# A change to a kernel

A Trainium2 kernel in raw Bass. Each change is traced through the code before it is run; then its result is given, and at the end why.

## The inputs

From the reference program:

~~~python
kernel_name = 'mk_audio_tower_d1_tok_audfeat256_r4_e2b839'
~~~

The reference program's inputs, by name, type and shape:

~~~text
x: float32 [64, 1, 10240]
L0_tok_conv0_w: float32 [128, 1, 10]
L0_tok_conv0_b: float32 [128]
L0_tok_conv1_w: float32 [128, 128, 8]
L0_tok_conv1_b: float32 [128]
L0_tok_conv2_w: float32 [128, 128, 4]
L0_tok_conv2_b: float32 [128]
L0_tok_conv3_w: float32 [128, 128, 4]
L0_tok_conv3_b: float32 [128]
L0_tok_n0_w: float32 [128]
L0_tok_n0_b: float32 [128]
L0_tok_n1_w: float32 [128]
L0_tok_n1_b: float32 [128]
L0_tok_n2_w: float32 [128]
L0_tok_n2_b: float32 [128]
L0_tok_n3_w: float32 [128]
L0_tok_n3_b: float32 [128]
L0_tok_n4_w: float32 [128]
L0_tok_n4_b: float32 [128]
L0_tok_mlp_w1: float32 [128, 512]
L0_tok_mlp_b1: float32 [512]
L0_tok_mlp_w2: float32 [512, 512]
L0_tok_mlp_b2: float32 [512]
L0_tok_mlp_w3: float32 [512, 1]
L0_tok_mlp_b3: float32 [1]
L0_attn_Wq: float32 [64, 64]
L0_attn_bq: float32 [64]
L0_attn_Wk: float32 [64, 64]
L0_attn_bk: float32 [64]
L0_attn_Wv: float32 [64, 64]
L0_attn_bv: float32 [64]
L0_ffn_route_id: int32 [64]
L0_ffn_Wi: float32 [128, 64]
L0_ffn_bi: float32 [128]
L0_ffn_Wr: float32 [2, 16, 128, 128]
L0_ffn_br: float32 [2, 16, 128]
L0_ffn_Ws: float32 [2, 1, 128, 128]
L0_ffn_bs: float32 [2, 1, 128]
L0_ffn_Wo: float32 [64, 128]
L0_ffn_bo: float32 [64]
~~~

## The kernel

This version passes the check below. Parts that the changes do not touch are left out, as marked.

~~~python
import math
from contextlib import ExitStack
import concourse.bass as bass
from concourse import mybir
F32 = mybir.dt.float32
F32R = mybir.dt.float32r
BF16 = mybir.dt.bfloat16
I32 = mybir.dt.int32
ALU = mybir.AluOpType
ACT = mybir.ActivationFunctionType
AX = mybir.AxisListType
P = 128
B = 64
L = 10240
EPS = 1e-5
# ... lines 16 to 19 left out
GS = 4
NG = B // GS
CHUNKS = 8
CH = T0 // CHUNKS
# ... lines 24 to 26 left out
NTAP = K0 + 1
# ... lines 28 to 44 left out
D = 64
# ... lines 46 to 64 left out
FULL = conv_tiles(LOOP_FROM)
FULLN = norm_tiles(LOOP_FROM)
def before(g, tiles, full_from):
    if isinstance(g, int):
        return sum(len(tiles(i)) for i in range(g))
# ... lines 70 to 72 left out
def norms_before(g):
    return before(g, norm_tiles, 3)
def until(eng, sem, count):
    if isinstance(count, int) and count <= 0:
        return
    eng.wait_ge(sem, count)
# ... lines 79 to 90 left out
def has(g, what):
    if not isinstance(g, int):
        return True
    return {"conv1": g < NG, "conv2": 0 <= g - 1 < NG, "conv3": 0 <= g - 2 < NG, "next": g + 1 < NG,
            "batch": 0 <= g - 1 and g <= LAST}[what]
def tiles_of(g, tiles, full):
    return tiles(g) if isinstance(g, int) else full
BASE = (("F", [P, B * T3], F32), ("cols", [P, NCOLS], F32), ("ident", [P, P], F32),
        ("bc", [P, 3], F32))
BOTH_FIRST = (("W1", [P, 2, DM], F32R), ("raw", [P, (KC + 1) * DM], F32), ("wc1", [P, 2, 8, P], F32R),
              ("R", [P, RSLOTS, T0], F32R))
CONV_FIRST = (("wc23", [P, 2, 8, P], F32R), ("W0", [P, P], F32R), ("selV", [P, 2, VROWS], F32),
              ("vs", [P, T1], F32), ("iv", [P, T1], F32), ("rs", [P, T1], F32), ("RB", [P, NWIDE, T1], F32))
# ... lines 104 to 107 left out
SETS = (("xs", [P, XW], F32), ("XT0", [P, 2, SBLK * P], F32), ("TG", [P, BLK, NTAP], F32),
        ("prod", [P, 2, STEP_T * K0], F32), ("red", [P, 2, STEP_T], F32), ("var0", [P, CH], F32), ("rstd0", [P, CH], F32))
SET_ROWS = (("S", [P, SR, 2, CH], F32R), ("ps", [P, 3, CH], F32))
PROLOGUE = (("S0", [P, SR0, 2, CH], F32R), ("Gs", [NTAP, NTAP], F32), ("c0", [P, NTAP], F32), ("c0c", [P, NTAP], F32),
# ... lines 112 to 131 left out
def buffers(nc, base):
    sb = {}
    def lay(at, table):
        for name, shape, dt in table:
            sb[name] = at.enter_context(nc.sbuf_tensor(name, shape, dt))
# ... lines 137 to 163 left out
def pull(steps, n):
    for _ in range(n):
        next(steps, None)
def audio_kernel(nc, a, out):
    with ExitStack() as ctx:
        sb = buffers(nc, ctx)
        bank = [ctx.enter_context(nc.psum_tensor(f"bank{i}", [P, 512], F32)) for i in range(8)]
# ... lines 171 to 217 left out
class Signals:
    def __init__(self, nc, ctx):
# ... lines 220 to 223 left out
        self.logits_in = [sem(f"logits_in{par}") for par in range(2)]
# ... lines 225 to 245 left out
        self.inv_ready = sem("inv_ready")
# ... lines 247 to 265 left out
        self.var_done = sem("var_done")
        self.vs_done = sem("vs_done")
        self.iv_done = sem("iv_done")
        self.rs_done = sem("rs_done")
        self.roots_out = sem("roots_out")
        self.wide_in = [sem(f"wide_in{i}") for i in range(NWIDE)]
        self.n_done = sem("n_done")
# ... lines 273 to 322 left out
def convolutions(nc, a, sb, s, bank):
    F, cols, ident, bc, W1, wc1, R, wc23 = sb["F"], sb["cols"], sb["ident"], sb["bc"], sb["W1"], sb["wc1"], sb["R"], sb["wc23"]
    W0, selV, RB, vs, iv, rs, A0 = sb["W0"], sb["selV"], sb["RB"], sb["vs"], sb["iv"], sb["rs"], sb["A0"]
    Y1, sq1, A1, A2, N, AF, Y23, sq23, xs, XT0 = sb["Y1"], sb["sq1"], sb["A1"], sb["A2"], sb["N"], sb["AF"], sb["Y23"], sb["sq23"], sb["xs"], sb["XT0"]
    TG, Gs, c0, c0c, onesC, prod, red, var0, rstd0 = sb["TG"], sb["Gs"], sb["c0"], sb["c0c"], sb["onesC"], sb["prod"], sb["red"], sb["var0"], sb["rstd0"]
# ... lines 328 to 331 left out
    quad_done, prod_done, red_done, var_ready, inv_ready = s.quad_done, s.prod_done, s.red_done, s.var_ready, s.inv_ready
# ... lines 333 to 335 left out
    conv3_done, y_done, var_done, vs_done, iv_done = s.conv3_done, s.y_done, s.var_done, s.vs_done, s.iv_done
    rs_done, roots_out, wide_in, n_done, relu_done = s.rs_done, s.roots_out, s.wide_in, s.n_done, s.relu_done
# ... lines 338 to 341 left out
    roots_of = nc.dram_tensor("roots", (2 * GS, T1), F32, kind="Internal").ap()
    P0, V = bank[0:2] + bank[5:7], bank[4]
    def sums_of(par, tile):
        return (Y1 if tile[0] == 1 else Y23)[:, par, row_of(tile) % ROW2, :]
    def squares_of(par, tile):
        at = square_of(tile, par)
# ... lines 348 to 350 left out
    def phases(k):
        return xs[:, k:k + STR0 * (CH - 1) + 1:STR0].rearrange("p (q r) -> p r q", r=4)
# ... lines 353 to 360 left out
    def rows_stored(eng, group):
        for m in range(NTAP * group, NTAP * (group + 1)):
            if m == NTAP * (group + 1) - 1 or row_out(m) not in [row_out(x) for x in range(m + 1, NTAP * (group + 1))]:
                eng.wait_ge(row_out(m), 16 * (row_times(m) + 1))
    def sync(sp):
        sp.dma_start(c0[:, :], a["c0"]).then_inc(c0_in, 16)
        x = a["xpad"]
        def load_x(group):
            if group:
                sp.wait_ge(scaled, NTAP * group)
            src = bass.AP(x.tensor, x.offset + group * SET * LPAD, [(LPAD, SET), (STR0 * CH, CHUNKS), (1, XW)])
# ... lines 372 to 380 left out
        def store(m):
            group, k = divmod(m, NTAP)
            sp.wait_ge(low_ready, m + 1)
            rows = scratch[k:2 * NTAP:NTAP, group * SET * T0:(group + 1) * SET * T0]
            sp.dma_start(rows.rearrange("i (p t) -> p i t", p=P), row_slot(m).bitcast(F32)).then_inc(row_out(m), 16)
        def roots_stored(g):
            sp.wait_ge(rs_done, g)
            for turn in range(2):
                sp.dma_start(roots_of[turn * GS:(turn + 1) * GS, :], rs[turn:P:VROWS, :]).then_inc(roots_out, 16)
        def wide(g, n, tile):
            at = norms_before(g) + n
            group, turn = lane_of(tile)
            if n == 0:
                sp.wait_ge(roots_out, 32 * g)
            until(sp, n_done, at - NWIDE + 1)
            src = bass.AP(roots_of.tensor, roots_of.offset + (turn * GS + group) * T1, [(0, P), (1, T1)])
# ... lines 397 to 400 left out
        def step(g, par):
            norms = list(enumerate(norm_tiles(g)))
            def rows(place):
                for m in rows_at(g, place):
                    store(m)
            def wides(first, end):
                for n, tile in norms[first:end]:
                    wide(g, n, tile)
            if g == NSETS * SET_GROUPS - SET_GROUPS:
                rows_stored(sp, NSETS - 1)
# ... lines 411 to 422 stand in the diff
            wides(5, 7)
            rows(4)
        each_iteration(sp, step)
    def gpsimd(pool):
        nc.gpsimd.memset(R[:, :, :].bitcast(F32), 1.0).then_inc(ones_out, 1)
        pool.wait_ge(ones_out, 1)
        def low(m):
# ... lines 430 to 453 left out
        def borders(g, n, tile):
# ... lines 455 to 458 left out
            buf, w, c = (A1, T2, slice(s, s + 1)) if level == 1 else (A2, T3, slice(2 * s, 2 * s + 2))
# ... lines 460 to 463 left out
        def step(g, par):
            norms = tiles_of(g, norm_tiles, FULLN)
            for m in rows_at(g, 0):
                low(m)
            if has(g, "conv1"):
                for t in range(3):
                    borders0(g * 4 + (t + 1), (t + 1) % 2)
                    for m in rows_at(g, t + 1):
                        low(m)
            for n in range(len(norms)):
                borders(g, n, norms[n])
            for m in rows_at(g, 4):
                low(m)
            if has(g, "next"):
                borders0(g * 4 + 4, 0)
        each_iteration(pool, step)
    def scalar(act, ahead_steps):
# ... lines 481 to 491 left out
        def turned_out(j):
            act.wait_ge(turned, j + 1)
            until(act, quad_done, j - 1)
            src = bank[j % 2] if j < NSTEP else bank[7]
            nc.scalar.activation(XT0[0:BW, j % 2, :], src[0:BW, 0:SBLK * P], ACT.Copy).then_inc(xt0_ready, 1)
        def high(m):
            act.wait_ge(scaled, m + 1)
            if row_times(m):
                act.wait_ge(row_out(m), 16 * row_times(m))
            nc.scalar.activation(row_slot(m)[:, 0, :], ps[:, m % 3, :], ACT.Copy).then_inc(high_ready, 1)
        def roots(group):
            act.wait_ge(inv_ready, group + 1)
            nc.scalar.activation(rstd0[:, :], var0[:, :], ACT.Sqrt).then_inc(rstd_ready, 1)
        for j in range(NSTEP):
            turned_out(j)
        roots(0)
        for m in range(NTAP):
            high(m)
        def relu0(clip, slot, r):
            act.wait_ge(conv0_done, clip * 4 + (r + 1))
            until(act, conv1_done, clip - 1)
            nc.scalar.activation(A0[:, slot, 0, r, 1:T1 + 1], P0[r][:, :], ACT.Relu).then_inc(h0_high, 1)
        def centre(g, par, n, tile):
            level, s = tile
            src = conv_bank(g, n)
            done, count = {1: (conv1_done, g * 4 + (s + 1)), 2: (conv2_done, (g - 1) * 2 + (s + 1)),
                           3: (conv3_done, g - 1)}[level]
            act.wait_ge(done, count)
            until(act, n_done, norms_before(g))
            bias = bc[:, level - 1:level]
            nc.scalar.activation(sums_of(par, tile), src[:, :], ACT.Identity, bias=bias)
            until(act, var_done, g - 1 if tile == (1, 0) else g)
            nc.scalar.activation(squares_of(par, tile), src[:, :], ACT.Square, bias=bias).then_inc(y_done, 1)
        def relu(g, par, n, tile):
            level, s = tile
            at = norms_before(g) + n
            slot = n % NRING
            act.wait_ge(n_done, at + 1)
# ... lines 530 to 532 left out
            elif level == 1:
# ... lines 534 to 538 left out
            if level != 3:
                until(act, al_done, splits_before(g) + max(n - NRING + 1, 0))
            nc.scalar.activation(dst, src, ACT.Relu, scale=cols[:, CG + level - 1:CG + level],
                                 bias=cols[:, CN + level - 1:CN + level]).then_inc(relu_done, 1)
        def w2_high_part(k):
            if k == 0:
                act.wait_ge(mlp_in, 32)
                act.wait_ge(conv0_done, (B - 1) * 4)
# ... lines 547 to 552 stand in the diff
        def step(g, par):
# ... lines 554 to 586 stand in the diff
            if conv1:
                ahead = [lambda r=r: relu0(g * 4 + 4, 0, r) for r in range(4)] if has(g, "next") else \
                    [lambda k=k: w2_high_part(k) for k in range(KC)]
            if conv1:
                order = relus[:4] + centres[:1] + ahead[:1] + relus[4:5] + ahead[1:2] + relus[5:6] + centres[1:2] \
                    + relus[6:] + ahead[2:] + centres[2:]
                if not has(g, "next"):
                    order = relus[:4] + centres[:1] + ahead[:2] + relus[4:5] + ahead[2:3] + relus[5:6] + ahead[3:] + relus[6:] \
                        + [gelu_ahead] + centres[1:2] + [gelu_ahead] + centres[2:3] + [gelu_ahead] + centres[3:] + [gelu_ahead]
            elif g == NG:
                order = [gelu_ahead] * 3 + relus[:5] + [gelu_ahead] + relus[5:] + centres + [gelu_ahead]
            elif g == NG + 1:
# ... lines 599 to 601 left out
            if step_at(g, 3):
                order.insert(min(2, len(relus)), lambda: turned_out(step_at(g, 3)))
            for work in order:
                work()
            for m in rows_at(g, 4):
                high(m)
        each_iteration(act, step)
    def vector(dve, ahead_steps):
        count = [0]
        def chain(ins):
            count[0] += 1
            ins.then_inc(wsetup, 1)
# ... lines 614 to 621 left out
        chain(nc.vector.tensor_reduce(w0m[:, 0:1], w0[:, 0, :], AX.X, ALU.add))
        chain(nc.vector.tensor_scalar(w0m[:, 1:2], w0m[:, 0:1], w0k[:, 0:1], 1.0 / P, ALU.mult, ALU.mult))
        chain(nc.vector.tensor_scalar(w0t[:, 0, :], w0[:, 0, :], w0m[:, 1:2], None, ALU.subtract))
        chain(nc.vector.tensor_tensor(w0t[:, 0, :], w0t[:, 0, :], w0[:, 1, :], ALU.mult))
        chain(nc.vector.tensor_copy(w0p[:, :], w0t[:, 0, :]))
        chain(nc.vector.tensor_tensor(w0t[:, 1, :], w0t[:, 0, :], w0p[:, :].bitcast(F32), ALU.subtract))
        chain(nc.vector.tensor_reduce(part0[:, 0:1], ident[0:RROWS, 2 * NTAP:TAPROWS], AX.X, ALU.add))
        chain(nc.vector.tensor_tensor(part0[:, 1:2], part0[:, 0:1], ident[0:RROWS, RROWS - 1:RROWS], ALU.add))
        chain(nc.vector.tensor_scalar(part0[:, 2:3], part0[:, 1:2], -1.0, 1.0, ALU.mult, ALU.add))
        chain(nc.vector.tensor_scalar(w0t[:, 0, :], w0p[:, :].bitcast(F32), part0[:, 2:3], None, ALU.mult))
        chain(nc.vector.memset(W0[:, :].bitcast(F32), 0.0))
        chain(nc.vector.scalar_tensor_tensor(W0[0:RROWS, :], w0t[:, 1, :], part0[:, 1:2], w0t[:, 0, :], ALU.mult, ALU.add))
        def quadratic(j):
            i, d = j % NSTEP, j % 2
            dve.wait_ge(quad_done, j + 1)
            z = quad_bank(j)[:, 0:STEP_T * NTAP].rearrange("p (t k) -> p t k", k=NTAP)
            nc.vector.tensor_tensor(prod[:, d, :].rearrange("p (t k) -> p t k", k=K0), z[:, :, 0:K0],
                                    patches(xs, i), ALU.mult).then_inc(prod_done, 1)
            dve.wait_ge(prod_done, j + 1)
            nc.vector.tensor_reduce(red[:, d, :], prod[:, d, :].rearrange("p (t k) -> p t k", k=K0), AX.X,
                                    ALU.add).then_inc(red_done, 1)
            dve.wait_ge(red_done, j + 1)
            nc.vector.tensor_tensor(var0[:, i * STEP_T:(i + 1) * STEP_T], red[:, d, :], z[:, :, K0], ALU.add)\
                .then_inc(var_ready, 1)
        def scale(m):
            k = m % NTAP
            if k == 0:
                dve.wait_ge(rstd_ready, m // NTAP + 1)
            if m >= 3:
                dve.wait_ge(low_ready, m - 2)
            o = ps[:, m % 3, :].rearrange("p (r q) -> p r q", r=4)
            rq = rstd0[:, :].rearrange("p (q r) -> p r q", r=4)
            if k < K0:
# ... lines 655 to 667 stand in the diff
        for turn in range(2):
            nc.vector.memset(selV[:, turn, turn:6:2], 1.0)
        dve.wait_ge(gram_steps, 4)
        nc.vector.tensor_tensor(bc[:, :], cols[:, CB:CB + 3], bank[4][:, 16:19], ALU.subtract).then_inc(psetup, 1)
        dve.wait_ge(w_in, 16)
        def split_taps(part, first):
# ... lines 674 to 684 stand in the diff
                                           A0[:, slot, 0, r, 1:T1 + 1].bitcast(F32), ALU.max, ALU.subtract)\
                .then_inc(h0_low, 1)
        def normalise(g, par, n, tile):
            at = norms_before(g) + n
            slot = n % NRING
            dve.wait_ge(wide_in[at % NWIDE], 16 * (at // NWIDE + 1))
            until(dve, relu_done, norms_before(g) + max(n - NRING + 1, 0))
            nc.vector.tensor_tensor(N[:, slot, :], RB[:, at % NWIDE, :], sums_of(1 - par, tile), ALU.mult)\
                .then_inc(n_done, 1)
        def split(g, par, n, tile):
            level, s = tile
            if level == 3:
                return
            at = norms_before(g) + n
            slot = n % NRING
            dve.wait_ge(relu_done, at + 1)
            if level == 1:
                src = AF[:, slot, :].rearrange("p (r q) -> p r q", r=2)
                hi, lo = (A1[:, part, :, s, 1:T2 + 1] for part in range(2))
                until(dve, conv2_done, (g - 1) * 2)
            else:
                src = AF[:, slot, :].rearrange("p (r s q) -> p r s q", r=2, s=2)
                hi, lo = (A2[:, part, :, 2 * s:2 * s + 2, 1:T3 + 1] for part in range(2))
                until(dve, conv3_done, g - 2)
            nc.vector.tensor_copy(hi, src).then_inc(ah_done, 1)
            dve.wait_ge(ah_done, splits_before(g) + n + 1)
            nc.vector.tensor_tensor(lo, src, hi.bitcast(F32), ALU.subtract).then_inc(al_done, 1)
        for r in range(4):
            low0(0, 0, r)
        def step(g, par):
# ... lines 715 to 722 stand in the diff
                for r in range(4):
                    low0(g * 4 + 1, 1, r)
                    if not has(g, "next"):
                        if r < 2:
# ... lines 727 to 781 stand in the diff
                nc.vector.tensor_copy(sb["W1"][:, 0], raw1).then_inc(s.w1_split, 1)
            else:
                dve.wait_ge(s.w1_split, 1)
                nc.vector.tensor_tensor(sb["W1"][:, 1], raw1, sb["W1"][:, 0].bitcast(F32), ALU.subtract).then_inc(s.w1_split, 1)
        def w2_low_part(k):
            dve.wait_ge(conv0_done, B * 4)
            dve.wait_ge(s.w2_high, k + 1)
            nc.vector.tensor_tensor(W2[:, 1, k, :], raw2[:, k, :], W2[:, 0, k, :].bitcast(F32), ALU.subtract)\
                .then_inc(s.w2_low, 1)
        each_iteration(dve, step)
    def tensor(pe, ahead_steps):
# ... lines 793 to 801 left out
        def turn(j):
            i, d = j % NSTEP, j % 2
            pe.wait_ge(x_in, 16 * (j // NSTEP + 1))
            until(pe, *((xt0_ready, j - 1) if j < NSTEP else (var_ready, j)))
            dst = bank[d] if j < NSTEP else bank[7]
            o = i * STEP_T * STR0
            for t in range(SBLK):
                mm = nc.tensor.transpose(dst[0:BW, t * P:(t + 1) * P],
                                         xs[:, o + t * BLK * STR0:o + t * BLK * STR0 + BW], ident[:, :])
            mm.then_inc(turned, 1)
        def quad(j):
            pe.wait_ge(xt0_ready, j + 1)
            if j < NSTEP:
                until(pe, var_ready, j - 1)
            for t in range(SBLK):
                c = slice(t * BLK * NTAP, (t + 1) * BLK * NTAP)
                mm = nc.tensor.matmul(quad_bank(j)[:, c], XT0[0:BW + 1, j % 2, t * P:(t + 1) * P],
                                      TG[0:BW + 1, :, :].rearrange("j t k -> j (t k)"), start=True, stop=True)
            mm.then_inc(quad_done, 1)
        turn(0)
        for j in range(NSTEP):
            if j + 1 < NSTEP:
                turn(j + 1)
            quad(j)
        def conv0(clip, r, slot):
# ... lines 827 to 829 left out
            until(pe, h0_low, at - 3)
            nc.tensor.matmul(P0[r][:, :], W0[:, :], R[:, slot, :].rearrange("p (e r q) -> p r e q", e=CHUNKS, r=4)[:, r], start=True, stop=True)\
                .then_inc(conv0_done, 1)
        def conv1(g, s, fill):
            clip = g * 4 + s
            until(pe, y_done, left_before(g, s))
# ... lines 836 to 838 left out
            for m, r in INNER_TAPS + BORDER_TAPS:
# ... lines 840 to 843 left out
                elif n == 12:
                    pe.wait_ge(h0_pads, clip * 4 + 4)
                for w, x in PASSES:
                    mm = nc.tensor.matmul(conv_bank(g, s)[:, :], wc1[:, w, tap, :], A0[:, s % 2, x, r, o:o + T1],
# ... lines 848 to 851 left out
                    elif n in fill:
                        fill[n]()
        def conv_small(g, level, s, fill, done):
# ... lines 855 to 859 left out
            until(pe, y_done, left_before(g, at))
# ... lines 861 to 863 left out
            cl = slice(2 * s, 2 * s + 2) if level == 2 else slice(0, 4)
            for m, psi in ((0, 0), (1, 1), (0, 1), (1, 0)):
# ... lines 866 to 869 left out
                for wp, x in PASSES:
                    mm = nc.tensor.matmul(dst[:, :], wc23[:, wp, first + tap, :], buf[:, x, psi, cl, o:o + w],
# ... lines 872 to 876 left out
        def conv2(g, s, fill):
            norms = tiles_of(g, norm_tiles, FULLN)
            conv_small(g, 2, s, fill, splits_before(g) + norms.index((1, 2 * s + 1)) + 1)
        def conv3(g, fill):
            norms = tiles_of(g, norm_tiles, FULLN)
            conv_small(g, 3, 0, fill, splits_before(g) + norms.index((2, 1)) + 1)
        def variances(g, par):
            tiles = tiles_of(g, conv_tiles, FULL)
            pe.wait_ge(y_done, convs_before(g + 1))
            until(pe, vs_done, g)
            begun = set()
            for tile in sorted(tiles, key=lambda t: lane_of(t)[1]):
                group, turn = lane_of(tile)
                last = tile == max((t for t in tiles if lane_of(t)[0] == group), key=lambda t: lane_of(t)[1])
                mm = nc.tensor.matmul(V[group * VROWS:(group + 1) * VROWS, :], selV[:, turn, :],
                                      squares_of(par, tile), start=group not in begun, stop=last)
                begun.add(group)
            mm.then_inc(var_done, 1)
        pe.wait_ge(psetup, 1)
        for r in range(4):
            conv0(0, r, 0)
        def step(g, par):
            tiles = tiles_of(g, conv_tiles, FULL)
            conv1_on = has(g, "conv1")
            def patch(r):
                if conv1_on and has(g, "next"):
# ... lines 903 to 923 stand in the diff
                conv1(g, 2, fills(2))
                conv1(g, 3, fills(3))
            if conv1_on and has(g, "next"):
                conv3(g, in_conv3) if has(g, "conv3") else [work() for work in in_conv3.values()]
                if has(g, "conv2"):
                    conv2(g, 0, in_conv2)
                    conv2(g, 1, {})
                else:
                    for work in in_conv2.values():
                        work()
            elif conv1_on:
                pull(ahead_steps, 2)
                conv3(g, {})
                conv2(g, 0, {})
                pull(ahead_steps, 1)
                conv2(g, 1, {})
                pull(ahead_steps, 1)
            elif g == NG:
                pull(ahead_steps, 4)
                conv3(g, {})
                pull(ahead_steps, 1)
                conv2(g, 0, {})
                conv2(g, 1, {})
            elif g == NG + 1:
                pull(ahead_steps, 4)
# ... lines 949 to 953 left out
def mlp_order(i):
    return [t for t in MLP_ORDER if t[0] == 2 or i + 1 < NG]
# ... lines 956 to 962 left out
MLP_CHUNKS = mlp_before(NG - 1) + KC
class Half:
    def __init__(self, nc, ctx, i):
        self.rows = slice(i * B // 2, (i + 1) * B // 2)
        self.groups = (i + 1) * NG // 2
        self.steps, self.turned, self.ready = (
            ctx.enter_context(nc.semaphore(f"{name}{i}")) for name in ("imp_steps", "cs_turned", "csT_ready"))
def importance_add(nc, dve, half, sb, s):
# ... lines 971 to 973 left out
    for par in range(2):
        dve.wait_ge(s.logits_in[par], 16 * KC * half.groups // 2)
    nc.vector.tensor_reduce(sb["impn"][r, :], sb["LG"][r, :, :].rearrange("b k t -> b t k"), AX.X, ALU.add).then_inc(half.steps, 1)
# ... lines 977 to 980 left out
def importance_cumulate(nc, dve, half, sb):
# ... lines 982 to 984 left out
    nc.vector.tensor_scalar(impn[r, :], imp[r, :], TEMP, None, ALU.add).then_inc(half.steps, 1)
    dve.wait_ge(half.steps, 5)
    nc.vector.tensor_reduce(isum[r, 0:1], impn[r, :], AX.X, ALU.add).then_inc(half.steps, 1)
    dve.wait_ge(half.steps, 6)
    nc.vector.reciprocal(isum[r, 1:2], isum[r, 0:1]).then_inc(half.steps, 1)
    dve.wait_ge(half.steps, 7)
    nc.vector.tensor_scalar(imp[r, :], impn[r, :], isum[r, 1:2], float(D), ALU.mult, ALU.mult).then_inc(half.steps, 1)
    dve.wait_ge(half.steps, 8)
    nc.vector.tensor_tensor_scan(cs[r, 1:T3 + 1], ones[r, :], imp[r, :], 0.0, ALU.mult, ALU.add).then_inc(half.steps, 1)
# ... lines 994 to 1019 left out
def importance_mlp(nc, a, sb, s, bank):
# ... lines 1021 to 1025 left out
    var_done, n_done, relu_done, y_done = s.var_done, s.n_done, s.relu_done, s.y_done
# ... lines 1027 to 1030 left out
    def features(par):
        return sb["Fp0"] if par == 0 else sb["wc1"][:, 0].rearrange("p (w k) n -> p w (k n)", w=2)
    def first_layer(i, k):
        return sb["sq1"][:, 0 if i == 0 else k, :]
    def first_parts(par, part, k):
        at = (part * KC + k) * DM
        return A0[:, par].rearrange("p w r t -> p (w r t)")[:, at:at + DM]
    def second_layer(par, k):
        return Y1[:, par, k, :]
    def sync(sp):
        def logit_rows_out(i):
            par, hf = i % 2, i * GS
            sp.wait_ge(logit_rows, i + 1)
            for r in range(KC):
                src = Lrow[LSTEP * r:LSTEP * r + 1, par, :].rearrange("p (b t) -> p b t", t=T3)
                sp.dma_start(LG[hf:hf + GS, r, :], src).then_inc(s.logits_in[par], 16)
        sp.wait_ge(relu_done, norms_before(LAST + 1))
# ... lines 1048 to 1055 left out
        for i in range(2, NG):
            logit_rows_out(i)
    def gpsimd(pool):
        pool.wait_ge(tail_loaded, 16 * TAIL_LOADS)
        mats = wsh[:, :, 0:P]
        nc.gpsimd.tensor_tensor(mats, mats, ident[:, :].unsqueeze(1).broadcast_to([P, 2, P]), ALU.add)\
            .then_inc(tail_summed, 1)
        pool.wait_ge(tail_summed, 1)
        for part in range(2):
            shared_part = wsh[:, part, :].unsqueeze(1).broadcast_to([P, SUMMED, EW])
            for e in range(0, NE, SUMMED):
                some = wx[:, part, e:e + SUMMED, :]
                nc.gpsimd.tensor_tensor(some, some, shared_part, ALU.add).then_inc(tail_summed, 1)
# ... lines 1069 to 1072 left out
    def scalar(act, tail_steps):
        def gelu(n, layer, k, i):
            act.wait_ge(z_sums, n + 1)
            if layer == 1:
                if i == 0:
                    act.wait_ge(var_done, NG - 1)
                    until(act, z_low, k)
                elif i == 1:
                    act.wait_ge(var_done, NG)
# ... lines 1082 to 1085 left out
            else:
                if i < 2:
                    act.wait_ge(n_done, norms_before(NG + i))
# ... lines 1089 to 1103 left out
        for i in range(NG):
            for j, (layer, k) in enumerate(mlp_order(i)):
# ... lines 1106 to 1113 left out
                pull(tail_steps, PRIMED["scalar"].get((i, j), 0))
                yield
        logits(NG - 1)
    def vector(dve, tail_steps):
        def split_f(i):
            if i == 1:
                dve.wait_ge(conv1_done, B)
            dve.wait_ge(relu_done, norms_before(i + LOOP_FROM + 1))
            part = features(i % 2)
            nc.vector.tensor_copy(part[:, 0, :], F[:, i * DM:(i + 1) * DM]).then_inc(f_high, 1)
            dve.wait_ge(f_high, i + 1)
            nc.vector.tensor_tensor(part[:, 1, :], F[:, i * DM:(i + 1) * DM], part[:, 0, :].bitcast(F32),
                                    ALU.subtract).then_inc(f_low, 1)
        def split_z(n, i, k):
# ... lines 1128 to 1130 left out
            hi, lo = (first_parts(i % 2, part, k) for part in range(2))
# ... lines 1132 to 1134 left out
        dve.wait_ge(relu_done, norms_before(LOOP_FROM + 1))
        part = features(0)
        nc.vector.tensor_copy(part[:, 0, :], F[:, 0:DM]).then_inc(f_high, 1)
        yield
        dve.wait_ge(f_high, 1)
        nc.vector.tensor_tensor(part[:, 1, :], F[:, 0:DM], part[:, 0, :].bitcast(F32), ALU.subtract).then_inc(f_low, 1)
# ... lines 1141 to 1146 left out
        for i in range(NG):
            for j, (layer, k) in enumerate(mlp_order(i)):
# ... lines 1149 to 1154 left out
                if j + 1 == len(mlp_order(i)) and i + 2 < NG:
                    split_f(i + 2)
                pull(tail_steps, PRIMED["vector"].get((i, j), 0))
                yield
    def tensor(pe, tail_steps):
        def piece(n, layer, k, i, kc):
            if kc == 0:
                until(pe, z_gelu, bank_free(n))
# ... lines 1163 to 1174 left out
        def logits(i):
            pe.wait_ge(z_gelu, mlp_before(i) + mlp_order(i).index((2, KC - 1)) + 1)
            if i == 0:
                pe.wait_ge(y_done, convs_before(NG + 1))
            until(pe, logit_rows, i)
            for k in range(KC):
                row = slice(LSTEP * k, LSTEP * k + 1)
# ... lines 1182 to 1190 left out
        for i in range(NG):
            for j, (layer, k) in enumerate(mlp_order(i)):
# ... lines 1193 to 1198 left out
                for kc in range(depth):
                    piece(n, layer, k, i + 1 if layer == 1 else i, kc)
                    if kc + 1 == depth:
# ... lines 1202 to 1205 left out
                        pull(tail_steps, PRIMED["tensor"].get((i, j), 0))
                    yield
        logits(NG - 1)
# ... lines 1209 to 1213 left out
ROUNDS = NG // W
LAG = {"front": 2, "first": 1, "second": 0, "experts": -1}
def groups(k, part):
    first = (k + LAG[part]) * W
    return [q for q in range(first, first + W) if 0 <= q < NG]
def pool_attend_experts(nc, a, sb, s, bank, out):
# ... lines 1220 to 1242 left out
    def sync(sp):
        sp.wait_ge(tail_summed, 1 + 2 * NE // SUMMED)
        sp.wait_ge(s.logit_sums, NG)
# ... lines 1246 to 1258 left out
        for h in range(S):
            sp.wait_ge(stored[h], 16 * (NG // S))
    def gpsimd(pool):
# ... lines 1262 to 1272 left out
        def with_bias(q):
            pool.wait_ge(h1_ready, q + 1)
            until(pool, o_ready, q - S + 1)
            nc.gpsimd.tensor_tensor(H1b[:, q % S], H1[:, q % S], bo[:, :].unsqueeze(1).broadcast_to([P, GS, D]),
                                    ALU.add).then_inc(h1b_ready, 1)
# ... lines 1278 to 1289 left out
    def scalar(act):
        def first(q):
            act.wait_ge(norm_turned[0], q + 1)
            until(act, h1_ready, q - S + 1)
            nc.scalar.activation(H0[:, q % S].rearrange("p b n -> p (b n)"), first_bank(q)[:, 0:GS * D], ACT.Relu,
                                 scale=cols[:, CG4:CG4 + 1], bias=cols[:, CN4:CN4 + 1]).then_inc(h0_ready, 1)
# ... lines 1296 to 1307 left out
        def probs(q):
            act.wait_ge(shift_ready, q + 1)
            until(act, probs_turned, q - S + 1)
            for c in range(GS):
                ins = nc.scalar.activation(PR[:, q % S, c, :], second_bank(q)[:, c * P:(c + 1) * P], ACT.Exp,
                                           scale=D ** -0.5, bias=mx[:, q % S, 1, c:c + 1])
            ins.then_inc(probs_ready, 1)
        def probs_t(q):
            act.wait_ge(probs_turned, q + 1)
            until(act, attended, q - S + 1)
# ... lines 1318 to 1323 left out
        def hidden(l, q):
            act.wait_ge(hidden_done[1 + l], q + 1)
            for c in range(GS):
                clip = (c % 2) * 2 + c // 2
                ins = nc.scalar.activation(HF[:, q % S, 1 + l, c, :], expert_bank(q)[:, c * P:(c + 1) * P], ACT.Relu,
                                           bias=GW[:, q % S, clip, l, P:EW])
            ins.then_inc(hidden_ready[1 + l], 1)
# ... lines 1331 to 1362 left out
    def vector(dve):
        def moments_of(norm, n, src, ready, unbias, q):
            dve.wait_ge(ready, q + 1)
            for j in range(n):
                ins = nc.vector.bn_stats(st[:, q % S, norm, j, :], src(j))
            ins.then_inc(stats[norm], 1)
            dve.wait_ge(stats[norm], q + 1)
            for j in range(n):
                ins = nc.vector.bn_aggr(mv[:, q % S, norm, j, :], st[:, q % S, norm, j, :])
            ins.then_inc(moments[norm], 1)
            dve.wait_ge(moments[norm], q + 1)
            nc.vector.tensor_scalar(sd[:, q % S, norm, 0, 0:n], mv[:, q % S, norm, 0:n, 1], unbias, EPS, ALU.mult,
                                    ALU.add).then_inc(var_eps[norm], 1)
        def features(q):
            dve.wait_ge(f_turned, q + 1)
            until(dve, pooled, q - W + 1)
# ... lines 1379 to 1382 left out
        def norm_pooled(q):
            dve.wait_ge(invroot[0], q + 1)
            until(dve, norm_turned[0], q - S + 1)
            for j in range(2):
                ins = nc.vector.tensor_scalar(Xn[:, q % S, j, :], front_bank(q)[:, j * P:(j + 1) * P],
                                              mv[:, q % S, 0, j, 0:1], sd[:, q % S, 0, 1, j:j + 1], ALU.subtract,
                                              ALU.mult)
            ins.then_inc(normed[0], 1)
        def moments_first(q):
            moments_of(1, GS, lambda j: H0[:, q % S, j, :], h0_ready, 1.0, q)
        def values(q):
            dve.wait_ge(qkv_done, q + 1)
            dve.wait_ge(constants, 2)
            until(dve, attended, q - S + 1)
            nc.vector.tensor_tensor(Vt[:, q % S, :, 0:D], first_bank(q)[:, 0:2 * P].rearrange("p (b d) -> p b d", b=GS),
                                    bv[:, :, :].rearrange("p a (o d) -> p (a o) d", o=2), ALU.add)\
                .then_inc(v_ready, 1)
        def maxima(q):
# ... lines 1401 to 1404 left out
            nc.vector.tensor_scalar(mx[:, q % S, 1, :], mx[:, q % S, 0, :], -D ** -0.5, None, ALU.mult)\
                .then_inc(shift_ready, 1)
        def residual(q):
            dve.wait_ge(attended, q + 1)
            sums = second_bank(q)[:, 0:GS * (D + 1)].rearrange("p (b d) -> p b d", b=GS)
            nc.vector.reciprocal(prob_sums[:, q % S, :], sums[:, :, D]).then_inc(inv_sum, 1)
            dve.wait_ge(inv_sum, q + 1)
            until(dve, h1b_ready, q - S + 1)
            for c in range(GS):
                ins = nc.vector.scalar_tensor_tensor(H1[:, q % S, c, :], sums[:, c, 0:D], prob_sums[:, q % S, c:c + 1],
                                                     H0[:, q % S, c, :], ALU.mult, ALU.add)
            ins.then_inc(h1_ready, 1)
        def less_mean(i, H, q):
            dve.wait_ge(moments[1 + i], q + 1)
            until(dve, norm_turned[1 + i], q - S + 1)
            mean = mv[:, q % S, 1 + i, :, 0:1].broadcast_to([P, GS, D])
            nc.vector.tensor_tensor(Xa[:, q % S, i], H[:, q % S], mean, ALU.subtract).then_inc(centred[i], 1)
        def layer_norm(i, q):
            dve.wait_ge(invroot[1 + i], q + 1)
            dve.wait_ge(centred[i], q + 1)
            scale = sd[:, q % S, 1 + i, 1, :].unsqueeze(2).broadcast_to([P, GS, D])
            nc.vector.tensor_tensor(Xa[:, q % S, i], Xa[:, q % S, i], scale, ALU.mult).then_inc(normed[1 + i], 1)
        def moments_second(q):
            moments_of(2, GS, lambda j: H1[:, q % S, j, :], h1_ready, 1.0, q)
        def outputs(q):
            dve.wait_ge(out_done, q + 1)
            dve.wait_ge(h1b_ready, q + 1)
            until(dve, stored[q % S], 16 * (q // S))
            nc.vector.tensor_tensor(O[:, q % S].rearrange("p b d -> p (b d)"), expert_bank(q)[:, 0:GS * D],
                                    H1b[:, q % S].rearrange("p b d -> p (b d)"), ALU.add).then_inc(o_ready, 1)
# ... lines 1435 to 1474 left out
    def tensor(pe):
        def turn_features(q):
            until(pe, normed[0], q - W + 1)
# ... lines 1478 to 1489 left out
        def turn_pooled(q):
            pe.wait_ge(normed[0], q + 1)
            until(pe, v_ready, q - W + 1)
# ... lines 1493 to 1495 left out
        def turn_normed(i, dst, q):
            pe.wait_ge(normed[1 + i], q + 1)
            if i == 1:
                pe.wait_ge(half.ready, 2)
                until(pe, o_ready, q - W + 1)
# ... lines 1501 to 1517 left out
        def scores(turn, q):
            one = (turn + q) % 2
            if turn == 0:
                pe.wait_ge(s.z_gelu, MLP_CHUNKS)
                pe.wait_ge(qk_ready, 2 * q + 2)
                until(pe, h1_ready, q - W + 1)
            else:
                pe.wait_ge(half_scores, q + 1)
            r = slice(one * D, (one + 1) * D)
# ... lines 1527 to 1530 left out
            mm.then_inc((half_scores, scores_done)[turn], 1)
# ... lines 1532 to 1543 left out
        def hidden0(turn, q):
            one = (turn + q) % 2
            if turn == 0:
# ... lines 1547 to 1549 left out
            r = slice(one * D, (one + 1) * D)
            nc.tensor.matmul(expert_bank(q)[:, one * 2 * P:(one + 1) * 2 * P], wi[r, :],
                             XT[r, q % S, 1].rearrange("p a c -> p (a c)"), start=True, stop=True)\
                .then_inc((half_hidden, hidden_done[0])[turn], 1)
# ... lines 1554 to 1615 left out
                yield
            for q in groups(k, "first"):
                values(q)
                yield
            if k == 0:
                importance_turn(nc, pe, half, sb, expert_banks(bank))
    return Engines(sync, gpsimd, scalar, vector, tensor)
def second_weights(R):
# ... lines 1624 to 1629 stand in the diff
    return 2 + (convs_before(g) + n) % 2
# ... lines 1631 to 1637 stand in the diff
    if set_at(g) < NSETS and g % SET_GROUPS < 2:
        return set_at(g) * NSTEP + (g % SET_GROUPS) * 4 + place
    return 0
def root_at(g):
    return set_at(g) if set_at(g) < NSETS and g % SET_GROUPS == 2 else 0
def rows_at(g, place):
    if set_at(g) >= NSETS:
        return []
    return [set_at(g) * NTAP + k for k in ROWS_AT.get((g % SET_GROUPS, place), ())]
# ... lines 1647 to 1650 left out
def square_of(tile, par):
    return NTILE * par if tile == (1, 0) else row_of(tile)
# ... lines 1653 to 1660 left out
def kernel(**x):
# ... lines 1662 to 1670 left out
    for q in range(3):
        for part in range(3):
            r = ROWS * q + NTAP * part
# ... lines 1674 to 1698 left out
    arrays.update({
# ... lines 1700 to 1716 left out
~~~

## The check

Each version is built for the chip and then run in the instruction-level simulator with its race detector on. The run must end, and the outputs must be finite and agree with the reference within bounds. A version can fail by a data race, a semaphore race, a deadlock, NaN or inf, wrong values, a read of memory that it has not written, or a refusal by the build. The simulator fills memory that was never written with NaN and refuses most reads of bytes that still belong to an earlier tile.

## Change 1, to the kernel above

~~~diff
--- before.py
+++ after.py
@@ -411,12 +411,12 @@
                 for dst, name in ((raw1, "mlp1"), (raw2, "mlp2")):
                     sp.dma_start(dst, a[name]).then_inc(mlp_in, 16)
             rows(0)
+            if has(g, "batch"):
+                roots_stored(g)
+            wides(0, 3)
             rows(1)
             if g % SET_GROUPS == SET_GROUPS - 1 and set_at(g) + 1 < NSETS:
                 load_x(set_at(g) + 1)
-            if has(g, "batch"):
-                roots_stored(g)
-            wides(0, 3)
             rows(2)
             wides(3, 5)
             rows(3)
@@ -547,6 +547,10 @@
             nc.scalar.activation(W2[:, 0, k, :], raw2[:, k, :], ACT.Copy).then_inc(s.w2_high, 1)
         def gelu_ahead():
             pull(ahead_steps, 1)
+        def batch_roots(g):
+            act.wait_ge(iv_done, g * 4)
+            until(act, n_done, norms_before(g))
+            nc.scalar.activation(rs[:, :], iv[:, :], ACT.Sqrt).then_inc(rs_done, 1)
         act.wait_ge(psetup, 1)
         for r in range(4):
             relu0(0, 0, r)
@@ -554,33 +558,28 @@
             tiles = tiles_of(g, conv_tiles, FULL)
             norms = tiles_of(g, norm_tiles, FULLN)
             conv1 = has(g, "conv1")
-            if root_at(g):
-                roots(root_at(g))
             for m in rows_at(g, 0):
                 high(m)
             if conv1:
-                for t in range(2):
+                for t in range(3):
                     for r in range(4):
                         relu0(g * 4 + (t + 1), (t + 1) % 2, r)
-                        if r == 1 and step_at(g, t):
+                        if r == 1 and t == 1 and has(g, "batch"):
+                            batch_roots(g)
+                        if (t, r) in ((1, 0), (2, 1)):
+                            for m in rows_at(g, t):
+                                high(m)
+                        if r == 2 and step_at(g, t):
                             turned_out(step_at(g, t))
-                    for m in rows_at(g, t + 1):
-                        high(m)
+                    if t == 1 and root_at(g):
+                        roots(root_at(g))
+                    if t == 2:
+                        for m in rows_at(g, 3):
+                            high(m)
                     centre(g, par, t, tiles[t])
-            if g >= NG:
+            else:
                 pull(ahead_steps, 3)
-            if has(g, "batch"):
-                act.wait_ge(iv_done, g * 4)
-                until(act, n_done, norms_before(g))
-                nc.scalar.activation(rs[:, :], iv[:, :], ACT.Sqrt).then_inc(rs_done, 1)
-            if conv1:
-                for r in range(4):
-                    relu0(g * 4 + 3, 1, r)
-                    if r == 1 and step_at(g, 2):
-                        turned_out(step_at(g, 2))
-                for m in rows_at(g, 3):
-                    high(m)
-                centre(g, par, 2, tiles[2])
+                batch_roots(g)
             relus = [lambda n=n: relu(g, par, n, norms[n]) for n in range(len(norms))]
             centres = [lambda n=n: centre(g, par, n, tiles[n]) for n in range(3 if conv1 else 0, len(tiles))]
             ahead = []
@@ -655,13 +654,17 @@
                 nc.vector.tensor_tensor(o, phases(k), rq, ALU.mult).then_inc(scaled, 1)
             else:
                 nc.vector.tensor_copy(o, rq).then_inc(scaled, 1)
-        def inverse(group):
+        def inverse(group, parts=(slice(0, CH),)):
             dve.wait_ge(var_ready, (group + 1) * NSTEP)
             chain(nc.vector.tensor_scalar(rstd0[:, :], var0[:, :], 1.0 / (P - 1), EPS, ALU.mult, ALU.add))
-            nc.vector.reciprocal(var0[:, :], rstd0[:, :]).then_inc(inv_ready, 1)
+            for part in parts:
+                ins = nc.vector.reciprocal(var0[:, part], rstd0[:, part])
+                if part == parts[-1]:
+                    ins.then_inc(inv_ready, 1)
+                yield
         for j in range(NSTEP):
             quadratic(j)
-        inverse(0)
+        pull(inverse(0), 2)
         for m in range(NTAP):
             scale(m)
         chain(nc.vector.memset(selV[:, :, :], 0.0))
@@ -674,11 +677,15 @@
             taps = wraw[:, first:first + 8, :]
             chain(nc.vector.tensor_reduce(wmean[:, first:first + 8], taps, AX.X, ALU.add))
             chain(nc.vector.tensor_scalar(wmean[:, first:first + 8], wmean[:, first:first + 8], 1.0 / P, None, ALU.mult))
+            yield
             mean = wmean[:, first:first + 8].unsqueeze(2).broadcast_to([P, 8, P])
             chain(nc.vector.tensor_tensor(taps, taps, mean, ALU.subtract))
+            yield
             chain(nc.vector.tensor_copy(part[:, 0], taps))
+            yield
             nc.vector.tensor_tensor(part[:, 1], taps, part[:, 0].bitcast(F32), ALU.subtract).then_inc(psetup, 1)
-        split_taps(wc1, 0)
+            yield
+        pull(split_taps(wc1, 0), 5)
         def low0(clip, slot, r):
             dve.wait_ge(h0_high, clip * 4 + (r + 1))
             nc.vector.scalar_tensor_tensor(A0[:, slot, 1, r, 1:T1 + 1], P0[r][:, :], 0.0,
@@ -715,8 +722,11 @@
             norms = tiles_of(g, norm_tiles, FULLN)
             conv1 = has(g, "conv1")
             batch = has(g, "batch")
-            if root_at(g):
-                inverse(root_at(g))
+            between = iter(())
+            if g == 0:
+                between = split_taps(wc23, 8)
+            elif batch:
+                between = inverse_variances(g)
             for m in rows_at(g, 0):
                 scale(m)
             if conv1:
@@ -727,55 +737,58 @@
                             w1_part(r)
                         else:
                             pull(ahead_steps, 1)
-            if g == 0:
-                split_taps(wc23, 8)
-            if step_at(g, 0):
-                quadratic(step_at(g, 0))
+                    if r >= 1:
+                        pull(between, 1)
+            pull(between, 5)
             for m in rows_at(g, 1):
                 scale(m)
-            if batch:
-                dve.wait_ge(var_done, g)
-                nc.vector.tensor_scalar(vs[:, :], V[:, :], 1.0 / (P - 1), EPS, ALU.mult, ALU.add)\
-                    .then_inc(vs_done, 1)
-            for part, r in ((0, 0), (1, 1), (None, 2), (2, 3), (3, None)):
-                if conv1 and r is not None:
+            inverses = inverse(root_at(g), (slice(0, CH // 2), slice(CH // 2, CH))) if root_at(g) else iter(())
+            if conv1:
+                for r in range(4):
                     low0(g * 4 + 2, 0, r)
-                if batch and part is not None:
-                    if part == 0:
-                        dve.wait_ge(vs_done, g)
-                    c = slice(part * P, (part + 1) * P)
-                    nc.vector.reciprocal(iv[:, c], vs[:, c]).then_inc(iv_done, 1)
-            if step_at(g, 1):
-                quadratic(step_at(g, 1))
-            for m in rows_at(g, 2):
-                scale(m)
+                    if r == 0 and step_at(g, 0):
+                        quadratic(step_at(g, 0))
+                    if r in (1, 2):
+                        pull(inverses, 1)
+            else:
+                pull(ahead_steps, 3)
             if conv1:
                 low0(g * 4 + 3, 1, 0)
-            if g >= NG:
-                pull(ahead_steps, 3)
-            if conv1:
-                for r in range(1, 4):
-                    low0(g * 4 + 3, 1, r)
-            if step_at(g, 2):
-                quadratic(step_at(g, 2))
+                if step_at(g, 1):
+                    quadratic(step_at(g, 1))
+                low0(g * 4 + 3, 1, 1)
+                for m in rows_at(g, 2):
+                    scale(m)
+                low0(g * 4 + 3, 1, 2)
+                low0(g * 4 + 3, 1, 3)
             for m in rows_at(g, 3):
                 scale(m)
-            for n in range(9):
-                if n < len(norms):
-                    normalise(g, par, n, norms[n])
-                if 0 <= n - 2 < len(norms):
-                    split(g, par, n - 2, norms[n - 2])
-                if n >= 5 and conv1:
+            for n in range(8):
+                for part in NORM_ORDER[n]:
+                    if part < len(norms):
+                        normalise(g, par, part, norms[part])
+                for part in SPLIT_ORDER[n]:
+                    if part < len(norms):
+                        split(g, par, part, norms[part])
+                if n in (1, 4) and step_at(g, 2 + n // 4):
+                    quadratic(step_at(g, 2 + n // 4))
+                if n >= 4 and conv1:
                     if has(g, "next"):
-                        low0(g * 4 + 4, 0, n - 5)
+                        low0(g * 4 + 4, 0, n - 4)
                     else:
-                        w2_low_part(n - 5)
-            if step_at(g, 3):
-                quadratic(step_at(g, 3))
+                        w2_low_part(n - 4)
             for m in rows_at(g, 4):
                 scale(m)
             if NG - 1 <= g < LAST:
                 pull(ahead_steps, 5)
+        def inverse_variances(g):
+            dve.wait_ge(var_done, g)
+            nc.vector.tensor_scalar(vs[:, :], V[:, :], 1.0 / (P - 1), EPS, ALU.mult, ALU.add).then_inc(vs_done, 1)
+            dve.wait_ge(vs_done, g)
+            for part in range(4):
+                c = slice(part * P, (part + 1) * P)
+                nc.vector.reciprocal(iv[:, c], vs[:, c]).then_inc(iv_done, 1)
+                yield
         def w1_part(part):
             dve.wait_ge(mlp_in, 32)
             if part == 0:
@@ -903,21 +916,26 @@
                     conv0(g * 4 + 4, r, 0)
             def fills(s):
                 f = {}
+                if s == 0 and has(g, "batch"):
+                    f[8] = lambda: variances(g - 1, 1 - par)
                 if step_at(g, s):
-                    f.update({9: lambda: turn(step_at(g, s)), 21: lambda: quad(step_at(g, s))})
+                    f[14] = lambda: turn(step_at(g, s))
+                if s and step_at(g, s - 1):
+                    f[4] = lambda: quad(step_at(g, s - 1))
                 if s == 3:
                     return f
                 f = {**f, **{1 + 5 * r: lambda r=r: conv0(g * 4 + (s + 1), r, (s + 1) % RSLOTS) for r in range(4)}}
                 return f
             in_conv3 = {4: lambda: patch(0), 9: lambda: patch(1)}
+            if step_at(g, 3):
+                in_conv3[6] = lambda: quad(step_at(g, 3))
             in_conv2 = {3: lambda: patch(2), 8: lambda: patch(3)}
             if conv1_on:
                 conv1(g, 0, fills(0))
             if g >= NG:
                 pull(ahead_steps, 0 if g == NG else 2)
-            if has(g, "batch"):
+            if g >= NG:
                 variances(g - 1, 1 - par)
-            if g >= NG:
                 pull(ahead_steps, 15 if g == NG else 14)
             if conv1_on:
                 conv1(g, 1, fills(1))
@@ -1624,6 +1642,8 @@
     return R[:, :, :].rearrange("p w (k n) -> p w k n", k=KC)
 def raw_weights(raw):
     return raw[:, 0:DM], raw[:, DM:DM + KC * DM].rearrange("p (k n) -> p k n", k=KC)
+NORM_ORDER = ((0, 1), (), (2, 3), (4,), (5,), (6,), (), ())
+SPLIT_ORDER = ((0,), (1,), (2,), (3,), (4,), (5,), (6,), ())
 INNER_TAPS = ((0, 0), (0, 1), (1, 2), (1, 3))
 BORDER_TAPS = ((1, 0), (1, 1), (0, 2), (0, 3))
 def conv_bank_of(g, n):
@@ -1631,7 +1651,7 @@
 def left_before(g, n):
     return max(convs_before(g) + n - 1, 0)
 SET_GROUPS = SET // GS
-ROWS_AT = {(2, 1): (0, 1), (2, 2): (2, 3), (2, 3): (4, 5), (2, 4): (6,), (3, 0): (7, 8), (3, 1): (9, 10)}
+ROWS_AT = {(2, 2): (0, 1), (2, 3): (2, 3), (2, 4): (4, 5), (3, 0): (6, 7), (3, 1): (8, 9, 10)}
 def set_at(g):
     return g // SET_GROUPS + 1
 def step_at(g, place):
~~~

### Trace

1. Hunks in order.
 - Sync step: `roots_stored(g)` and `wides(0, 3)` move ahead of `rows(1)` and `load_x` (rs, roots, RB, row_out).
 - Scalar: `batch_roots` is a function, called at t=1, r=1. Highs move to (t,r) = (1,0) and (2,1), `turned_out` to r=2, and `roots` to the end of t=1 (iv, rs, rstd0, XT0).
 - Vector: `inverse` and `split_taps` become generators (wsetup, inv_ready, psetup).
 - Vector step: `between` runs among the low0 calls of clip 4g+1. Quadratics and scales move, and the norms and splits follow tables.
 - Tensor: variances sit at fill 8 of conv1(g,0), turn at 14, and quad at 4 of the next conv1 or 6 of conv3.
 - Tables: NORM_ORDER, SPLIT_ORDER and ROWS_AT.

2. Sizes. P=128 over CHUNKS=8 gives 16 clips a set if one chunk fills one partition, hence SET_GROUPS=4 and NG=16. ROWS_AT names rows 0..10 once each and in rising order: (2,2):0,1; (2,3):2,3; (2,4):4,5; (3,0):6,7; (3,1):8,9,10. The prologue loops over NTAP rows, which matches 11 rows.

3. Are all generators drained? `split_taps` has 4 yields. `pull(split_taps(wc1, 0), 5)` finishes it. For wc23 at g=0, r=1,2,3 take three stages, and `pull(between, 5)` runs the final subtract with its psetup increment. `inverse(0)` has one part, so two pulls end it. With two halves, the pulls at r=1 and r=2 perform both reciprocals, the second carrying `inv_ready`. `inverse_variances` has four yields: three pulls at r=1..3, then the rest; for g>=16 `pull(between, 5)` takes all four. iv_done therefore reaches 4g. The function is defined after `step` but before `each_iteration(dve, step)`, so the name exists.

4. Is the first reciprocal half covered by an increment on the second only? Both are on VectorE, which the Trainium skill (TensorE page) describes as strict FIFO, and the single increment sits on the later engine instruction. The reads of rstd0 follow the wait inside `chain`. The later write of rstd0 by ScalarE waits for inv_ready. Covered.

5. Variances at fill 8, with g=4. `pe.wait_ge(y_done, convs_before(g + 1))` called for g-1=3 needs the centres of step 3. ScalarE issues these before step 4, and they need convolutions already issued. `until(pe, vs_done, g)` needs 3, given by VectorE in step 3. V is bank 4; conv1 uses banks 2 and 3 and conv0 uses 0, 1, 5, 6, so the open accumulation group is in another bank. VectorE does low0(17,1,1), whose conv0 is at fill 6, then waits var_done 4 from fill 8. PE's waits at fills 11 and 16 are for low0 of clip 16, which the previous step did. No cycle.

6. iv and rs reuse. iv is rewritten by VectorE in step g after its own normalises of g-1. Those waited on wide_in, which followed roots_out and rs_done of g-1, so the older Sqrt has read iv. rs is rewritten after `until(act, n_done, norms_before(g))`, which likewise implies roots_out 32(g-1). The DRAM roots are rewritten after rs_done g, and that implies the older wide loads landed. The Sqrt at t=1, r=1 waits iv_done 4g; its producers need relu0 of clip 4g+1 and var_done g. Ordered.

7. Steps j through bank 7, with g=4. turn(j0) is at fill 14 of conv1(4,0) and waits var_ready j0, already given in g=1. ScalarE copies after relu0(17, r=2), whose conv0 is at 11. quad(j0) is at fill 4 of conv1(4,1). VectorE does low0(18,0,0), fed by fill 1, then quadratic(j0). turn(j1) at fill 14 waits for that quadratic. quad(j1) at fill 4 of conv1(4,2) is met after low0(19,1,0). turn(j2) at 14 waits for it and ScalarE takes it at t=2, r=2. So each reuse of bank 7 waits for var_ready before turn and for xt0_ready before quad. XT0's two slots are held by `until(act, quad_done, j - 1)`.

8. Steps j2 and j3 in the norm section. VectorE order: N0 N1 S0 S1 quadratic(j2) N2 N3 S2 N4 S3 N5 S4 quadratic(j3) low0 r0, N6 S5 low0 r1, S6 low0 r2, low0 r3. S1 needs relu 1. ScalarE issues relu 0, relu 1, then turned_out(j3), which waits turn(j3) at fill 14 of conv1(g,3), which waits quadratic(j2), which waits quad(j2) at fill 4. This closes without a loop. quad(j3) is at n=6 of conv3, after patch(0) at 4; patch(0) waits low0(4g+3, r=0), done. If conv3 needs the split of (2,1), its index must be at most 4. The tile list is left out; conv3 precedes conv2 on PE, which fits level 2 first. With no conv3 (g=0,1), the dict values run patch 0, patch 1, quad, and both patches wait for low0 already issued. At g=0 there are no relus, so turned_out is inserted first and waits for quadratic(j2), which has no norm before it.

9. Rings of N, AF and RB. N3 comes before S2. Its wait is relu_done for 3-NRING+1; relu 0 and relu 1 are already consumed by S0 and S1. Relu n waits splits up to n-NRING, all earlier in the VectorE order. N3 needs wide 3, issued by sync after rows(2) and waiting only for an earlier normalise. Each of 0..6 appears once and in rising order in both tables, so the positional waits such as `splits_before(g) + n + 1` still match. In step 15, w2_low_part(0) waits w2_high 1, which ScalarE issues before relu 4, or after centre 3; neither needs VectorE beyond N3 and S3.

10. Roots for a set, g=2. VectorE issues the second reciprocal half after low0(10,0,2). ScalarE waits inv_ready after relu0(10, r=3), so that low0 has its input. Scale of row 0 comes after low0(11,1,1) and waits rstd_ready, which ScalarE gave before t=2. High at (2,1) follows relu0(11, r=1). Scale of row 3 waits low of row 0, which pool does after borders0(10,·). No cycle.

11. Three rows at (3,1), g=3. Scale of row 10 waits low of row 7, done by pool at place 0. High of 8, 9, 10 comes at t=1, r=0, before batch_roots at r=1. Sync now stores 8..10 only after `sp.wait_ge(rs_done, g)`. Can a high wait on one of these stores? `act.wait_ge(row_out(m), ...)` waits for the slot's previous user. With SR of 3 or more, row 10 needs store 7 at most, which `rows(0)` issues before roots_stored. With SR=2, row 10 would need store 8, and sync would wait on ScalarE for ever. SR is left out, so no failure is shown. The `wides(0, 3)` ahead of `rows(1)` need earlier normalises only when NWIDE is 3 or more, also unseen; if it were 2, wide 2 would wait N0, which needs none of the rows at place 1 stored unless the R loads do.

12. load_x after rows(1) at g=3 waits `scaled` 22. The scales of rows 8..10 are issued by VectorE after low0(13,·), and those of rows 8 and 9 are the last readers of xs; turns are earlier through var_ready. The R loads for the next set are in left-out lines; pool's lows of rows 8..10 come right after borders0(13,·), and rs_done for that step needs no later pool work.

13. Weighing. Orders over V, iv, rs, bank 7, XT0 and the rings all close with retained waits. Operands keep their forms; the half-width reciprocal reads and writes SBUF on VectorE and is legal. The riskiest new access is variances inside conv1(g,0) with the early iv writes, closed by `until(pe, vs_done, g)` and, for iv, by VectorE's own normalises of g-1. The residual danger is a hang from the unseen SR, or from hidden R loads. The forecast is that the version will pass.

Verdict before the run: it passes the check (chance of passing: 77 in 100).

### Result

The version passed the check. It also gave the right result on a Trainium2 chip.

## Why change 1 passed

A near version deadlocked:

~~~text
DeadlockException: Deadlock detected!
simulate(): machine quiescent with 11 timeline(s) still parked — deadlock:
  Core 0: DVE waits for ACT, ACT waits for DVE.
  Core 0: DVE is stuck at I-6303 (TensorScalarPtr, kernel.py:687): h0_high (Sem152) is 44 and must be >= 45. ACT I-3381 (Activation, kernel.py:513) would add 1, but comes 6 instructions after I-3371, where ACT is stuck; 211 more instructions would add to it.
  Core 0: ACT is stuck at I-3371 (Activation, kernel.py:501): scaled (Sem132) is 11 and must be >= 12. DVE I-6308 (TensorTensor, kernel.py:650) would add 1, but comes 3 instructions after I-6303, where DVE is stuck; 32 more instructions would add to it.
[cut]
~~~

From that version to this one:

~~~diff
--- before.py
+++ after.py
@@ -567,10 +567,14 @@
                         if r == 1 and t == 1 and has(g, "batch"):
                             batch_roots(g)
+                        if (t, r) in ((1, 0), (2, 1)):
+                            for m in rows_at(g, t):
+                                high(m)
                         if r == 2 and step_at(g, t):
                             turned_out(step_at(g, t))
                     if t == 1 and root_at(g):
                         roots(root_at(g))
-                    for m in rows_at(g, t + 1):
-                        high(m)
+                    if t == 2:
+                        for m in rows_at(g, 3):
+                            high(m)
                     centre(g, par, t, tiles[t])
             else:
~~~

The tightest place is where ScalarE issues the row highs, since `high(m)` waits `scaled` and VectorE scales only between its `low0` calls.

At g=2 the rows of place 2 are set 1's first two, m=11 and 12. VectorE issues `scale(11)` after `low0(g * 4 + 3, 1, 1)`, so it first needs `h0_high` 46. The passing code puts the high at `(t, r)` = (2, 1), after `relu0(11, 1, 1)`. By then `h0_high` has its 46 increments issued.

The near version ran `rows_at(g, t + 1)` at the end of t=1, when only clips 0 to 10 had been issued: 44 increments. The message shows both ends. DVE waits in `low0(11, 1, 0)` for `h0_high` 45, while ACT waits in `high(11)` for `scaled` 12 with 11 present. The missing scale comes 3 instructions after DVE's stop, and the missing relu 6 after ACT's.

The deciding rule comes from the code and message: a wait on an engine's queue must not stand ahead of the increment that the partner needs to reach its own. The Trainium skill gives ScalarE and VectorE strict FIFO queues, so neither side can skip ahead. `roots(1)` still precedes t=2, so `scale(11)` finds `rstd_ready`.

The trace in hindsight. Step 10 decided it: "High at (2,1) follows relu0(11, r=1)", with the scale after `low0(11,1,1)`, is exactly the order the near version lacked. It closed that risk without spelling out the counts 45/46 and 12. Step 4 rests on the wait inside `chain`, which is left out; step 8 on the index of the (2,1) split; steps 11 and 12 on SR, NWIDE and the R loads. The pass settles that none of these hangs or races in the simulator. The message's `scaled` value of 11 before m=11 agrees with step 2's 11 rows a set.

To carry over. When work that waits on a partner engine is moved among a queue's other work, count for each wait the increments already issued on both queues, at the exact loop position on each side.
